# Edge-aggregating graph layers with softmax attention and a binary-tree feed-forward

A Trainium2 kernel in raw Bass, and a series of changes to it. Each change is traced through the code, then its result is given.

Each engine has a `Lane` that queues instructions in source order; a marked instruction adds one to the lane's semaphore, and `do` returns the pair on which later instructions wait. After transposing indices and weights, the kernel runs a softmax attention whose products pass through the eight banks of `ps`. Edges are then taken in 33 groups of 625 with three slots: VectorE builds one-hot rows in `hot`, ScalarE and GpSimd split the features into three bf16 parts, and TensorE accumulates adjacency counts and edge sums in PSUM, with `s_hot`, `s_esp` and `s_hotfree` as handshakes. Three graph layers follow, in which TensorE, VectorE and ScalarE step through five node tiles under the semaphores in `L`. A tree feed-forward then streams weight matrices through `ring`, and the sync queue stores the result.

## The inputs

The reference program's inputs, by name, type and shape:

~~~text
x: float32 [625, 256]
src: int32 [20625]
dst: int32 [20625]
edge_attr_64: float32 [20625, 64]
L0_gnn_Wn: float32 [3, 256, 256]
L0_gnn_bn: float32 [3, 256]
L0_gnn_We: float32 [3, 64, 256]
L0_gnn_be: float32 [3, 256]
L0_gnn_Wc: float32 [3, 512, 256]
L0_gnn_bc: float32 [3, 256]
L0_gnn_gamma: float32 [3, 256]
L0_gnn_beta: float32 [3, 256]
L0_mix_t: float32 [4]
L0_mix_w_qkv: float32 [256, 384]
L0_mix_mem_kv: float32 [2, 4, 32, 4]
L0_mix_w_out: float32 [128, 256]
L0_mix_b_out: float32 [256]
L0_mix_g_out: float32 [256]
L0_mix_g_pre: float32 [256]
L0_ffn_w1s: float32 [255, 256]
L0_ffn_b1s: float32 [255]
L0_ffn_w2s: float32 [255, 256, 256]
L0_ffn_b2s: float32 [255, 256]
~~~

## The kernel

This version passes the check below. Parts that the changes do not touch are left out, as marked.

~~~python
import numpy as np
import concourse.bass as bass
from concourse import mybir
from contextlib import ExitStack
F32 = mybir.dt.float32
BF16 = mybir.dt.bfloat16
F16 = mybir.dt.float16
I32 = mybir.dt.int32
ALU = mybir.AluOpType
ACT = mybir.ActivationFunctionType
AX = mybir.AxisListType
N = 625
D = 256
TP = 125
NT = N // TP
DE = 64
E = 20625
EC = 5
NG = E // (TP * EC)
NL = 3
H, DH, MEM = 4, 32, 4
HID = H * DH
LEVELS = 8
NODES = 2 ** LEVELS - 1
LEAVES = 2 ** (LEVELS - 1)
WIN = 128
NW = 5
R = NW * WIN
RES = 3
NRES = 2 ** RES - 1
RING = 12
NLHS = 3
EPS_LN = 1e-5
EPS_NORM = 1e-12
UNITS = [2 ** l + NW - 1 for l in range(LEVELS)]
BASE = [sum(UNITS[:l]) for l in range(LEVELS + 1)]
U = BASE[-1]
U_RES = BASE[RES]
class Lane:
    def __init__(self, sem):
        self.sem, self.n, self.queue = sem, 0, []
    def do(self, make, *after, mark=True):
        def emit(eng):
            for sem, value in after:
                eng.wait_ge(sem, value)
            ins = make(eng)
            if mark:
                ins.then_inc(self.sem, 1)
        self.queue.append(emit)
        self.n += mark
        return (self.sem, self.n)
    def run(self, emit):
        self.queue.append(emit)
def graph_layer(nc, x, src, dst, edge, Wn, bn, We, be, Wc, bc, gamma, beta, w_qkv, mem_kv, w_out, b_out, g_out,
                g_pre, w1s, b1s, w2s, b2s, out):
    ctx = ExitStack()
    with ctx:
        def sem(name):
            return ctx.enter_context(nc.semaphore(name))
        def sb(name, shape, dt=F32):
            return ctx.enter_context(nc.sbuf_tensor(name, shape, dt))
# ... lines 62 to 90 left out
        nid = sb("nid", [128, U])
        idxT = sb("idxT", [TP, 2, EC, NG])
        tiles_i = sb("tiles_i", [1, 2, NG], I32)
        reg_edge = sb("reg_edge", [128, NG * EC * DE])
        reg_hot = sb("reg_hot", [128, 9600])
        reg_mat = sb("reg_mat", [128, NT * N])
        reg_ring = sb("reg_ring", [128, RING * 2 * D])
        esplit = sb("esplit", [TP, 3, 3, EC * DE], BF16)
        def part(region, at, p, *dims):
            n = int(np.prod(dims))
            names = "abcd"[:len(dims)]
            flat = region[0:p, at:at + n]
            if len(dims) == 1:
                return flat
            return flat.rearrange(f"p ({' '.join(names)}) -> p {' '.join(names)}", **dict(zip(names, dims)))
        xin_flat = xin[:, :, :].rearrange("p t d -> p (t d)")
        erest = xin_flat[:, 0:3 * EC * DE].rearrange("p (b c) -> p b c", b=3)
        ET = xin_flat[0:66, 0:N]
        rows = xin_flat[0:9, 0:R]
        W12_flat = W12[:, :, :, :].rearrange("p k l d -> p (k l d)")
        gwT = W12_flat[:, 0:2 * N].rearrange("p (k t) -> p k t", k=2)
        xsT = W12_flat[:, 2 * N:2 * N + 2 * R].rearrange("p (k r) -> p k r", k=2)
        sel = part(reg_hot, 8320, 9, 9, 128)
        e_all = part(reg_edge, 0, TP, NG, EC * DE)
        AT = part(reg_edge, 0, TP, NT, N)
        Ec = part(reg_edge, 3125, TP, NL, NT, D)
        z1 = part(reg_edge, 6965, TP, NT, D)
        z2 = part(reg_edge, 8245, TP, NT, D)
        xhat = part(reg_hot, 0, TP, NT, D)
        y = part(reg_hot, 1280, TP, NT, D)
        xs = part(reg_edge, 0, 128, 2, LEVELS * R)
        hot = reg_hot[0:TP, :].bitcast(BF16).rearrange("p (b j c r) -> p b j c r", b=3, j=2, c=EC)
        qkv = part(reg_hot, 0, TP, NT, 3 * HID)
        Ek = part(reg_hot, 1920, TP, NT, HID)
        qT = part(reg_hot, 2560, HID, N)
        mo = part(reg_hot, 3185, TP, NT, D)
        xx = part(reg_hot, 4465, TP, NT, D)
        small = reg_hot[:, 5745:5745 + 1500]
        sq = part(reg_hot, 0, TP, NT, D)
        nrow = reg_hot[:, 0:LEVELS * R].bitcast(I32).rearrange("p (l r) -> p l r", l=LEVELS)
        nrow_flat = reg_hot[:, 0:LEVELS * R].bitcast(I32)
        Pm = part(reg_hot, 5120, TP, NT, R)
        idxf = part(reg_hot, 0, NG, 2, N)
        idxi = reg_hot[0:NG, 1250:2500].bitcast(I32).rearrange("p (j e) -> p j e", j=2)
        WnT = part(reg_mat, 0, 128, 2, NL, D)
        lhs_e = part(reg_mat, 1536, 128, 2, NL, 66)
        lhs_n = part(reg_mat, 1932, 128, 2, NL, 66)
        A = part(reg_mat, 0, TP, NT, N)
        PmT = part(reg_mat, 0, 128, NW, N)
        wn = part(reg_ring, 0, 128, 2, NL, D)
        wc = part(reg_ring, 1536, 128, 4, NL, D)
        we = part(reg_ring, 4608, DE, NL, D)
        wq = part(reg_ring, 5376, 128, 2, 3 * HID)
        ring = part(reg_ring, 0, 128, RING, 2, D)
        w1 = sb("w1", [128, 2, D])
        wo = sb("wo", [HID, D])
        gpT = sb("gpT", [128, 2])
        bnT = sb("bnT", [128, 2, NL])
        beT = sb("beT", [128, 2, NL])
        bcr = sb("bcr", [1, NL, D])
        e65 = sb("e65", [1, 66])
        bd = sb("bd", [HID, HID])
        mk = sb("mk", [HID, MEM])
        mkT = sb("mkT", [MEM, HID])
        mvT = sb("mvT", [MEM, HID])
        E_sb = sb("E_sb", [TP, NT, 66])
        ps = ctx.enter_context(nc.psum_tensor("ps", [128, 8, 512], F32))
        ps_flat = ps[:, :, :].rearrange("p b c -> p (b c)")
        V, S, G, T = Lane(sem("v_done")), Lane(sem("s_done")), Lane(sem("g_done")), Lane(sem("t_done"))
        Y = Lane(sem("y_unused"))
        def load(lane, name, to, frm, slow=False):
            s = sem(f"in_{name}")
            def emit(eng):
                eng.dma_start(to, frm, allow_slow_non_contiguous=slow).then_inc(s, 16)
            lane.run(emit)
            return (s, 16)
        def mm(to, lhsT, rhs, start, stop, *after, mark=False):
            return T.do(lambda e: e.matmul(to, lhsT, rhs, start=start, stop=stop, skip_group_check=True),
                        *after, mark=mark)
        def tr(to, frm, k, *after, mark=False):
            return T.do(lambda e: e.transpose(to, frm, ident[0:k, 0:k]), *after, mark=mark)
        groups = "(g e) -> g e"
        t_src = load(Y, "src", idxi[:, 0, :], src.rearrange(groups, g=NG))
        t_dst = load(Y, "dst", idxi[:, 1, :], dst.rearrange(groups, g=NG))
        t_x = load(Y, "x", xin[:, :, :], x.rearrange("(t p) d -> p t d", p=TP))
        t_wq = load(Y, "wq", wq, w_qkv.rearrange("(k p) d -> p k d", p=128))
        t_wn = [load(Y, f"wn{l}", wn[:, :, l, :], Wn[l].rearrange("(k p) d -> p k d", p=128)) for l in range(NL)]
# ... lines 178 to 181 left out
        for q in range(3):
            part_e = edge[q * per * EC * TP:(q + 1) * per * EC * TP, :]
            t_e.append(load(Y, f"e{q}", e_all[:, q * per:(q + 1) * per, :],
                            part_e.rearrange("(g p c) f -> p g (c f)", g=per, c=EC)))
        t_w1 = [load(Y, "w1a", w1[:, 0, :], w1s[0:128, :]), load(Y, "w1b", w1[0:127, 1, :], w1s[128:NODES, :])]
        t_b2 = [load(Y, "b2a", b2t[:, 0, :], b2s[0:128, :]), load(Y, "b2b", b2t[0:127, 1, :], b2s[128:NODES, :])]
# ... lines 188 to 212 left out
        t_be = G.do(lambda e: e.affine_select(out=below[:, :], in_=below[:, :], compare_op=ALU.is_gt, fill=0.0,
                                              base=0, pattern=[[1, TP]], channel_multiplier=-1), g0)
        row0 = sb("row0", [128, 1])
        t_row = G.do(lambda e: e.iota(row0[:, :], [[0, 1]], base=0, channel_multiplier=1,
# ... lines 217 to 223 left out
        t_onef = G.do(lambda e: e.memset(ones[:, :], 1.0))
        t_zero = G.do(lambda e: e.memset(zeros_b[:, :], 0.0))
        t_lz = G.do(lambda e: e.memset(reg_mat[:, 1536:1536 + 792], 0.0))
        g0 = G.do(lambda e: e.memset(e65[:, :], 0.0))
        t_e65 = G.do(lambda e: e.memset(e65[:, 65:66], 1.0), g0)
        g0 = G.do(lambda e: e.memset(bd[:, :], 0.0))
        for h in range(H):
            t_bd = g0 = G.do(lambda e, h=h: e.memset(bd[h * DH:(h + 1) * DH, h * DH:(h + 1) * DH], DH ** -0.5), g0)
        i0 = V.do(lambda e: e.tensor_copy(idxf, idxi), t_src, t_dst)
        lim = small[0:NG, 0:2]
        tl = small[0:NG, 2:4]
        v0 = V.do(lambda e: e.tensor_reduce(out=lim[:, 0:1], in_=idxf[:, 1, :], axis=AX.X, op=ALU.min), i0)
        v0 = V.do(lambda e: e.tensor_reduce(out=lim[:, 1:2], in_=idxf[:, 1, :], axis=AX.X, op=ALU.max), i0)
        v0 = V.do(lambda e: e.tensor_scalar(tl[:, 0:1], lim[:, 0:1], float(TP), None, ALU.is_ge), v0)
        v0 = V.do(lambda e: e.tensor_scalar(tl[:, 1:2], lim[:, 1:2], float(TP), 1.0, ALU.is_ge, ALU.add), v0)
        for k in range(2, NT):
            v0 = V.do(lambda e, k=k: e.scalar_tensor_tensor(out=tl, in0=lim, scalar=float(k * TP), in1=tl,
                                                            op0=ALU.is_ge, op1=ALU.add), v0)
        for j in range(2):
            for c in range(EC):
                tr(ps[0:TP, 0, (j * EC + c) * NG:(j * EC + c + 1) * NG],
                   idxf[:, j, :].rearrange("g (p c) -> g c p", c=EC)[:, c, :], NG, t_id, i0)
        tr(ps[0:1, 1, 0:NG], tl[:, 0:1], NG, v0)
        p_idx = tr(ps[0:1, 1, NG:2 * NG], tl[:, 1:2], NG, mark=True)
        t_idx = V.do(lambda e: e.tensor_copy(idxT[:, :, :, :].rearrange("p j c g -> p (j c g)"),
                                             ps[0:TP, 0, 0:2 * EC * NG]), p_idx)
        t_til = V.do(lambda e: e.tensor_copy(tiles_i[:, :, :].rearrange("p j g -> p (j g)"), ps[0:1, 1, 0:2 * NG]))
        idx_free = t_til
# ... lines 252 to 304 left out
        for k in range(2):
            tr(ps[:, 0, k * 256:k * 256 + 128], w1[:, 0, k * 128:(k + 1) * 128], 128, t_w1[0], t_idx)
            p = tr(ps[:, 0, k * 256 + 128:k * 256 + 255], w1[0:127, 1, k * 128:(k + 1) * 128], 127, t_w1[1], mark=True)
        t_w1T = S.do(lambda e: e.copy(w1T[:, :, 0:NODES], ps[:, 0, :].rearrange("p (k n) -> p k n", k=2)[:, :, 0:NODES]),
                     p)
        def to_feature_major(frm, to, banks, when, free_at):
            done = []
            for i in range(NT):
                b = banks[i % 2]
                for k in range(2):
                    p = tr(ps[:, b, k * TP:(k + 1) * TP], frm[:, i, k * 128:(k + 1) * 128], TP, when[i],
                           *(done[i - 2:i - 1] if i >= 2 else free_at), mark=(k == 1))
                done.append(S.do(lambda e, i=i, b=b: e.copy(to[:, :, i * TP:(i + 1) * TP],
                                                            ps[:, b, 0:2 * TP].rearrange("p (k t) -> p k t", k=2)), p))
            return done
        for k in range(2):
            t_wqg = V.do(lambda e, k=k: e.tensor_scalar(wq[:, k, :], wq[:, k, :], gpT[:, k:k + 1], None, ALU.mult),
                         t_wq, t_gp)
        t_xnT = to_feature_major(xn, hT, (2, 3), t_xn, [ev[1], ev[2]])
        ss = small[0:TP, 8:8 + NT]
        nrm = small[0:TP, 16:16 + NT]
        s16 = small[0:TP, 24:24 + NT]
        for i in range(NT):
            a = S.do(lambda e, i=i: e.activation(mo[:, i, :], xn[:, i, :], ACT.Square, accum_out=ss[:, i:i + 1]), t_xn[i],
                     idx_free)
        a = S.do(lambda e: e.activation(nrm, ss, ACT.Sqrt), a)
        a = V.do(lambda e: e.tensor_scalar(nrm, nrm, EPS_NORM, float(1.0 / np.sqrt(D)), ALU.max, ALU.mult), a)
        t_s16 = V.do(lambda e: e.reciprocal(s16, nrm), a)
        t_xx = G.do(lambda e: e.tensor_tensor(xx, xin[:, :, :], xn[:, :, :], ALU.add), t_xn[-1], idx_free, t_bd)
        q_ev = []
        for i in range(NT):
            b = 4 + i % 2
            for k in range(2):
                p = mm(ps[0:TP, b, 0:3 * HID], hT[:, k, i * TP:(i + 1) * TP], wq[:, k, :], k == 0, k == 1, t_wqg,
                       t_xnT[i], free[4], free[5], *(q_ev[i - 2:i - 1]), mark=(k == 1))
            q_ev.append(S.do(lambda e, i=i, b=b: e.activation(qkv[:, i, :], ps[0:TP, b, 0:3 * HID], ACT.Copy,
                                                              scale=s16[:, i:i + 1]), p, t_s16, idx_free))
        km = small[:, 32:36]
        for i in range(NT):
            b, c = (6, i) if i < 4 else (7, 0)
            p = tr(ps[:, b, c * TP:(c + 1) * TP], qkv[:, i, HID:2 * HID], TP, q_ev[i], s_we, t_raug, mark=True)
        V.do(lambda e: e.tensor_reduce(out=km[:, 0:1], in_=ps[:, 6, 0:4 * TP], axis=AX.X, op=ALU.max), p)
        V.do(lambda e: e.tensor_reduce(out=km[:, 1:2], in_=ps[:, 7, 0:TP], axis=AX.X, op=ALU.max))
# ... lines 348 to 350 left out
        a = V.do(lambda e: e.tensor_scalar(kdiag, ident[:, :], km[:, 3:4], None, ALU.mult), a, t_id)
        p_kmax = mm(ps[:, 0, 0:HID], ones[:, :], kdiag, True, True, a, t_onef, t_w1T, mark=True)
        qv = qkv[:, :, 0:HID].rearrange("p t (h d) -> p t h d", h=H)
        qs = small[0:TP, 176:176 + NT * H]
        qb = qs.rearrange("p (t h) -> p t h", t=NT).unsqueeze(3).broadcast_to([TP, NT, H, DH])
        a = V.do(lambda e: e.tensor_reduce(out=qs.rearrange("p (t h) -> p t h", t=NT), in_=qv, axis=AX.X, op=ALU.max),
                 q_ev[-1])
        a = V.do(lambda e: e.tensor_tensor(qv, qv, qb, ALU.subtract), a)
        a = S.do(lambda e: e.activation(qkv[:, :, 0:HID], qkv[:, :, 0:HID], ACT.Exp), a)
        Em = small[0:MEM, 200:200 + HID]
        V.do(lambda e: e.tensor_tensor(Em, mkT[:, :], ps[0:MEM, 0, 0:HID], ALU.subtract), p_kmax, t_mkT)
        v1 = V.do(lambda e: e.tensor_tensor(Ek, qkv[:, :, HID:2 * HID],
                                            ps[0:TP, 0, 0:HID].unsqueeze(1).broadcast_to([TP, NT, HID]), ALU.subtract),
                  p_kmax, idx_free)
        S.do(lambda e: e.activation(Em, Em, ACT.Exp), v1)
        s_E = S.do(lambda e: e.activation(Ek, Ek, ACT.Exp))
        a = V.do(lambda e: e.tensor_reduce(out=qs.rearrange("p (t h) -> p t h", t=NT), in_=qv, axis=AX.X, op=ALU.add),
                 a)
        a = V.do(lambda e: e.reciprocal(qs, qs), a)
        v_q = V.do(lambda e: e.tensor_tensor(qv, qv, qb, ALU.mult), a)
        for i in range(NT):
            mm(ps[:, 1, 0:HID], qkv[:, i, 2 * HID:], Ek[:, i, :], i == 0, False, s_E, t_til)
        p_ctx = mm(ps[:, 1, 0:HID], mvT[:, :], Em, False, True, t_mvT, mark=True)
        for i in range(NT):
            mm(ps[:, 2, 0:1], Ek[:, i, :], ones[0:TP, 0:1], i == 0, False, t_xnT[-1], t_xnT[-2])
        p_ks = mm(ps[:, 2, 0:1], Em, ones[0:MEM, 0:1], False, True, mark=True)
        ctxm = small[:, 340:340 + HID]
        rks = small[:, 330:331]
        a1 = V.do(lambda e: e.tensor_tensor(ctxm, ps[:, 1, 0:HID], bd[:, :], ALU.mult), p_ctx, t_bd)
        a2 = V.do(lambda e: e.reciprocal(rks, ps[:, 2, 0:1]), p_ks)
        p = mm(ps[:, 3, 0:D], ctxm, wo[:, :], True, True, a1, t_wo, mark=True)
        ctxw = small[:, 480:480 + D]
        v_cw = V.do(lambda e: e.tensor_scalar(ctxw, ps[:, 3, 0:D], rks, None, ALU.mult), p, a2)
        for i in range(NT):
            b, c = (4, i) if i < 4 else (5, 0)
            p = tr(ps[:, b, c * TP:(c + 1) * TP], qkv[:, i, 0:HID], TP, v_q, q_ev[-1], mark=True)
        S.do(lambda e: e.copy(qT[:, 0:4 * TP], ps[:, 4, 0:4 * TP]), p, idx_free)
        s_qT = S.do(lambda e: e.copy(qT[:, 4 * TP:], ps[:, 5, 0:TP]))
        ss2 = small[0:TP, 740:740 + NT]
        v_mo = []
        for i in range(NT):
            b = 6 + i % 2
            p = mm(ps[0:TP, b, 0:D], qT[:, i * TP:(i + 1) * TP], ctxw, True, True, s_qT, v_cw, *(v_mo[i - 2:i - 1]),
                   mark=True)
            v_mo.append(V.do(lambda e, i=i, b=b: e.tensor_tensor(mo[:, i, :], ps[0:TP, b, 0:D], bout_b[:, :], ALU.add),
                             p, t_bo))
            a = S.do(lambda e, i=i: e.activation(sq[:, i, :], mo[:, i, :], ACT.Square, accum_out=ss2[:, i:i + 1]), v_mo[i])
        a = S.do(lambda e: e.activation(ss2, ss2, ACT.Sqrt), a)
        a = V.do(lambda e: e.tensor_scalar(ss2, ss2, EPS_NORM, float(1.0 / np.sqrt(D)), ALU.max, ALU.mult), a)
        a = V.do(lambda e: e.reciprocal(ss2, ss2), a)
        for i in range(NT):
            b2 = V.do(lambda e, i=i: e.scalar_tensor_tensor(out=mo[:, i, :], in0=mo[:, i, :], scalar=ss2[:, i:i + 1],
                                                            in1=gout_b[:, :], op0=ALU.mult, op1=ALU.mult), a, t_go)
        t_acc = V.do(lambda e: e.tensor_tensor(acc[:, :, :], mo, xx, ALU.add), b2, t_xx)
        s_hot, s_hotfree, s_hi, s_r1, s_mid, s_esp = (sem(n) for n in
                                                     ("hot", "hotfree", "ehi", "erest1", "emid", "esplit"))
        for b in range(8):
            p_z = mm(ps[:, b, :], zeros_b[:, 0:128], zeros_b[:, :], True, True, t_zero, t_acc, s_qT, t_xnT[-1],
                     t_raug, mark=True)
        def edges_pe(e):
            e.sem_inc(s_hotfree, 3)
            with e.Fori(0, NG // 3) as it:
                for b in range(3):
                    g = it * 3 + b
                    lo = e.value_load(tiles_i[0:1, 0, bass.ds(g, 1)], min_val=0, max_val=NT - 1)
                    hi = e.value_load(tiles_i[0:1, 1, bass.ds(g, 1)], min_val=1, max_val=NT)
                    with e.Fori(lo, hi) as t:
                        e.wait_ge(s_hot, g + 1)
                        e.wait_ge(s_esp, g + 1)
                        for c in range(EC):
                            lhsT = hot[:, b, 1, c, bass.ds(t * TP, TP)]
                            e.matmul(ps_flat[0:TP, bass.ds(t * 512, 512)], lhsT, hot[:, b, 0, c, 0:512],
                                     start=False, stop=False, skip_group_check=True)
                            e.matmul(ps_flat[0:TP, bass.ds(t * 256 + 2560, N - 512)], lhsT, hot[:, b, 0, c, 512:N],
                                     start=False, stop=False, skip_group_check=True)
                            for q in range(3):
                                e.matmul(ps_flat[0:TP, bass.ds(t * 256 + 2560 + N - 512, DE)], lhsT,
                                         esplit[:, b, q, c * DE:(c + 1) * DE],
                                         start=False, stop=False, skip_group_check=True)
                    e.drain().then_inc(s_hotfree, 1)
        T.run(lambda e: e.wait_ge(*t_til))
        T.run(edges_pe)
        edges_done = (s_hotfree, 3 + NG)
        def edges_dve(e):
            e.wait_ge(*p_z)
            with e.Fori(0, NG // 3) as it:
                for b in range(3):
                    g = it * 3 + b
                    e.wait_ge(s_hotfree, g + 1)
                    for j in range(2):
                        for c in range(EC):
                            ins = e.tensor_scalar(hot[:, b, j, c, :], iota[0:TP, :], idxT[:, j, c, bass.ds(g, 1)],
                                                  None, ALU.is_equal)
                    ins.then_inc(s_hot, 1)
        V.run(lambda e: e.wait_ge(*t_io))
        V.run(lambda e: e.wait_ge(*t_idx))
        V.run(edges_dve)
        def edges_act(e):
            for q in range(3):
                e.wait_ge(*t_e[q])
            with e.Fori(0, NG // 3) as it:
                for b in range(3):
                    g = it * 3 + b
                    e.wait_ge(s_hotfree, g + 1)
                    e.copy(esplit[:, b, 0, :], e_all[:, bass.ds(g, 1), :].rearrange("p o c -> p (o c)")).then_inc(s_hi, 1)
                    e.wait_ge(s_r1, g + 1)
                    e.copy(esplit[:, b, 1, :], erest[:, b, :]).then_inc(s_mid, 1)
        S.run(edges_act)
        def edges_pool(e):
            with e.Fori(0, NG // 3) as it:
                for b in range(3):
                    g = it * 3 + b
                    e.wait_ge(s_hi, g + 1)
                    e.tensor_tensor(erest[:, b, :], e_all[:, bass.ds(g, 1), :].rearrange("p o c -> p (o c)"),
                                    esplit[:, b, 0, :], ALU.subtract).then_inc(s_r1, 1)
                    e.wait_ge(s_mid, g + 1)
                    e.tensor_tensor(esplit[:, b, 2, :], erest[:, b, :], esplit[:, b, 1, :],
                                    ALU.subtract).then_inc(s_esp, 1)
        G.run(edges_pool)
        for t in range(NT):
            a = S.do(lambda e, t=t: e.activation(A[:, t, 0:512], ps[0:TP, t, :], ACT.Copy,
                                                 accum_out=cnt[:, 0, t:t + 1]), edges_done)
        s_A = a
        tail = ps_flat[0:TP, 2560:2560 + NT * 256].rearrange("p (t c) -> p t c", t=NT)
        V.do(lambda e: e.tensor_copy(A[:, :, 512:N], tail[:, :, 0:N - 512]), edges_done)
        v_A = V.do(lambda e: e.tensor_reduce(out=cnt[:, 1, :], in_=tail[:, :, 0:N - 512], axis=AX.X, op=ALU.add))
        a = V.do(lambda e: e.tensor_tensor(cnt[:, 2, :], cnt[:, 0, :], cnt[:, 1, :], ALU.add), v_A, s_A)
        a2 = V.do(lambda e: e.tensor_scalar(cnt[:, 3, :], cnt[:, 2, :], 1.0, None, ALU.max), a)
        v_rc = V.do(lambda e: e.reciprocal(rc[:, :], cnt[:, 3, :]), a2)
        a = V.do(lambda e: e.tensor_tensor(E_sb[:, :, 0:DE], tail[:, :, N - 512:N - 512 + DE],
                                           rc[:, :].unsqueeze(2).broadcast_to([TP, NT, DE]), ALU.mult), v_rc)
        a = V.do(lambda e: e.tensor_tensor(E_sb[:, :, 64], rc[:, :], cnt[:, 2, :], ALU.mult), v_rc)
        v_E = V.do(lambda e: e.memset(E_sb[:, :, 65:66], 1.0))
        at_ev = []
        for j in range(NT):
            b = 2 * (j % 2)
            for i in range(NT):
                to = ps[0:TP, b, i * TP:(i + 1) * TP] if i < 4 else ps[0:TP, b + 1, 0:TP]
                p = tr(to, A[:, i, j * TP:(j + 1) * TP], TP, s_A, v_A, *(at_ev[j - 2:j - 1]), mark=(i == NT - 1))
            S.do(lambda e, j=j, b=b: e.copy(AT[:, j, 0:4 * TP], ps[0:TP, b, 0:4 * TP]), p)
            at_ev.append(S.do(lambda e, j=j, b=b: e.copy(AT[:, j, 4 * TP:], ps[0:TP, b + 1, 0:TP])))
        t_AT = at_ev[-1]
        for i in range(NT):
# ... lines 494 to 498 left out
        for i in range(NT):
            ET_i = ET[:, i * TP:(i + 1) * TP]
            mm(ps[0:TP, 6, :], ET_i, rhs_aug[:, 0:2, :].rearrange("p l d -> p (l d)"), True, True, v_ET,
               *(ec_ev[-1:]))
            p = mm(ps[0:TP, 7, 0:D], ET_i, rhs_aug[:, 2, :], True, True, mark=True)
            V.do(lambda e, i=i: e.tensor_copy(Ec[:, 0:2, i, :], ps[0:TP, 6, :].rearrange("p (l d) -> p l d", l=2)), p)
            ec_ev.append(V.do(lambda e, i=i: e.tensor_copy(Ec[:, 2, i, :], ps[0:TP, 7, 0:D])))
        t_Ec = ec_ev[-1]
        L = {n: sem(f"l_{n}") for n in ("z1", "z2", "z1e", "z2e", "a", "y", "st", "ag", "v", "r", "sq", "xh", "t", "hT", "gb")}
        gb = sb("gb", [128, 2, 2])
        tick = sb("tick", [TP, 1])
        def layer_pe(e, it, last):
            for i in range(NT):
                if i == 0:
                    e.wait_ge(L["hT"], it * NT + NT)
                for n, half, b in (("z1", 0, i % 2), ("z2", 1, 2 + i % 2)):
                    if i >= 2:
                        e.wait_ge(L[n + "e"], it * NT + (i - 1))
                    for k in range(2):
                        ins = e.matmul(ps[0:TP, b, 0:D], hT[:, k, i * TP:(i + 1) * TP],
                                       W12[:, k, bass.ds(it, 1), half * D:(half + 1) * D].rearrange("p o d -> p (o d)"),
                                       start=(k == 0), stop=(k == 1))
                    ins.then_inc(L[n], 1)
            def back(i):
                e.wait_ge(L["xh"], it * NT + i + 1)
                if i >= 2:
                    e.wait_ge(L["hT"], it * NT + NT + (i - 1))
                for k in range(2):
                    ins = e.transpose(ps[:, 6 + i % 2, k * TP:(k + 1) * TP], xhat[:, i, k * 128:(k + 1) * 128],
                                      ident[0:TP, 0:TP])
                ins.then_inc(L["t"], 1)
            for i in range(NT):
                if i == 0:
                    e.wait_ge(L["z2e"], it * NT + NT)
                if i >= 2:
                    e.wait_ge(L["y"], it * NT + (i - 1))
                for j in range(NT):
                    ins = e.matmul(ps[0:TP, 4 + i % 2, 0:D], AT[:, j, i * TP:(i + 1) * TP], z2[:, j, :],
                                   start=(j == 0), stop=(j == NT - 1))
                ins.then_inc(L["a"], 1)
                if i >= 3 and not last:
                    back(i - 3)
            if not last:
                for i in range(NT - 3, NT):
                    back(i)
        def layer_dve(e, it):
            for i in range(NT):
                e.wait_ge(L["z1"], it * NT + i + 1)
                e.tensor_tensor(z1[:, i, :], ps[0:TP, i % 2, 0:D],
                                Ec[:, bass.ds(it, 1), i, :].rearrange("p o d -> p (o d)"), ALU.add).then_inc(L["z1e"], 1)
            def stats_of(i):
                e.wait_ge(L["a"], it * NT + i + 1)
                if i == 0:
                    e.wait_ge(L["z1e"], it * NT + NT)
                e.scalar_tensor_tensor(out=y[:, i, :], in0=ps[0:TP, 4 + i % 2, 0:D], scalar=rc[:, i:i + 1],
                                       in1=z1[:, i, :], op0=ALU.mult, op1=ALU.add).then_inc(L["y"], 1)
                e.wait_ge(L["y"], it * NT + i + 1)
                e.bn_stats(stats[:, i, :], y[:, i, :]).then_inc(L["st"], 1)
                e.wait_ge(L["st"], it * NT + i + 1)
                e.tensor_copy(tick[:, :], stats[:, i, 0:1])
                e.bn_aggr(mv[:, i, :], stats[:, i, :]).then_inc(L["ag"], 1)
                e.wait_ge(L["ag"], it * NT + i + 1)
                e.tensor_scalar(rv[:, 0, i:i + 1], mv[:, i, 1:2], EPS_LN, None, ALU.add).then_inc(L["v"], 1)
                e.wait_ge(L["v"], it * NT + i + 1)
                e.reciprocal(rv[:, 1, i:i + 1], rv[:, 0, i:i + 1]).then_inc(L["r"], 1)
            def scale(i):
                e.wait_ge(L["sq"], it * NT + i + 1)
                e.tensor_scalar(xhat[:, i, :], y[:, i, :], mv[:, i, 0:1], rstd[:, i:i + 1], ALU.subtract,
                                ALU.mult).then_inc(L["xh"], 1)
            for i in range(NT):
                stats_of(i)
                if i >= 1:
                    scale(i - 1)
            scale(NT - 1)
        def layer_act(e, it, last):
            for i in range(NT):
                e.wait_ge(L["z2"], it * NT + i + 1)
                e.copy(z2[:, i, :], ps[0:TP, 2 + i % 2, 0:D]).then_inc(L["z2e"], 1)
            if not last:
                e.copy(gb[:, 0, :], gT[:, :, bass.ds(it, 1)].rearrange("p k o -> p (k o)"))
                e.copy(gb[:, 1, :], bT[:, :, bass.ds(it, 1)].rearrange("p k o -> p (k o)")).then_inc(L["gb"], 1)
            def relu(i):
                if i == 0:
                    e.wait_ge(L["gb"], it + 1)
                e.wait_ge(L["t"], it * NT + i + 1)
                for k in range(2):
                    ins = e.activation(hT[:, k, i * TP:(i + 1) * TP], ps[:, 6 + i % 2, k * TP:(k + 1) * TP], ACT.Relu,
                                       bias=gb[:, 1, k:k + 1], scale=gb[:, 0, k:k + 1])
                ins.then_inc(L["hT"], 1)
            for i in range(NT):
                e.wait_ge(L["r"], it * NT + i + 1)
                e.activation(rstd[:, i:i + 1], rv[:, 1, i:i + 1], ACT.Sqrt).then_inc(L["sq"], 1)
                if i >= 3 and not last:
                    relu(i - 3)
            if not last:
                for i in range(NT - 3, NT):
                    relu(i)
        def layers(lane, start, body):
            def emit(e):
                start(e)
                with e.Fori(0, NL - 1) as it:
                    body(e, it, False)
                body(e, NL - 1, True)
            lane.run(emit)
        def start_pe(e):
            for w in (t_AT, t_Ec, t_W12, *t_xnT):
                e.wait_ge(*w)
            e.sem_inc(L["hT"], NT)
        def start_act(e):
            for k in range(2):
                e.wait_ge(*vec["g", k])
                e.wait_ge(*vec["b", k])
        layers(T, start_pe, layer_pe)
        layers(V, lambda e: e.wait_ge(*t_Ec), lambda e, it, last: layer_dve(e, it))
        layers(S, start_act, layer_act)
        t_x1 = []
# ... lines 615 to 770 left out
            def unit(u, b):
                off = e.value_load(tabs[0:1, 0, bass.ds(u, 1)], min_val=0, max_val=LEVELS * R - WIN)
                e.wait_ge(s_use, u + 1)
                e.scalar_tensor_tensor(out=lhs[:, b, :, :],
                                       in0=nrow_flat[:, bass.ds(off, WIN)].unsqueeze(1).broadcast_to([128, 2, WIN]),
                                       scalar=nid[:, bass.ds(u, 1)], in1=xs[:, :, bass.ds(off, WIN)],
                                       op0=ALU.is_equal, op1=ALU.mult).then_inc(s_lhs, 1)
# ... lines 778 to 788 left out
            def unit(u, b, rhs, *waits):
                wo_ = e.value_load(tabs[0:1, 1, bass.ds(u, 1)], min_val=0, max_val=(NW - 1) * D)
                e.wait_ge(s_lhs, u + 1)
                for s, v in waits:
                    e.wait_ge(s, v)
                for k in range(2):
                    ins = e.matmul(ps_flat[:, bass.ds(wo_, D)], lhs[:, b, k, :], rhs(k), start=False, stop=False,
                                   skip_group_check=True)
                ins.then_inc(s_use, 1)
            res_flat = w_res[:, :, :, :].rearrange("p n k d -> p (n k d)")
            def resident(u, b):
                at = e.value_load(tabs[0:1, 3, bass.ds(u, 1)], min_val=0, max_val=(NRES - 1) * 2 * D)
                unit(u, b, lambda k: res_flat[:, bass.ds(at + k * D, D)])
# ... lines 802 to 816 left out
        def units_load(e):
            e.wait_ge(*t_tab)
            e.wait_ge(*t_raug)
            e.wait_ge(*q_ev[-1])
            def fill(v, b):
                n = e.value_load(tabs[0:1, 2, bass.ds(v + U_RES, 1)], min_val=0, max_val=NODES - 1)
                e.wait_ge(s_use, v + (U_RES - RING + 1 + NLHS))
                e.dma_start(ring[:, b, :, :],
                            w2s[bass.ds(n, 1), :, :].rearrange("o (k p) d -> p (o k) d", p=128)).then_inc(s_ring[b], 16)
            def first(v, b):
                n = e.value_load(tabs[0:1, 2, bass.ds(v + U_RES, 1)], min_val=0, max_val=NODES - 1)
                e.dma_start(ring[:, b, :, :],
                            w2s[bass.ds(n, 1), :, :].rearrange("o (k p) d -> p (o k) d", p=128)).then_inc(s_ring[b], 16)
            for b in range(RING):
                first(b, b)
# ... lines 832 to 867 left out
        def store(e):
            for i in range(NT):
                e.wait_ge(*f_ev[i])
                e.dma_start(out_v[:, i, :], fin[:, i, :]).then_inc(s_out, 16)
            e.wait_ge(s_out, 16 * NT)
        Y.run(store)
        block = ctx.enter_context(nc.Block())
        for name, lane in (("sync", Y), ("gpsimd", G), ("scalar", S), ("vector", V), ("tensor", T)):
            def program(eng, lane=lane):
                for emit in lane.queue:
                    emit(eng)
            {"sync": block.sync, "gpsimd": block.gpsimd, "scalar": block.scalar, "vector": block.vector,
             "tensor": block.tensor}[name](program)
_INS = ["x", "src", "dst", "edge_attr_64", "L0_gnn_Wn", "L0_gnn_bn", "L0_gnn_We", "L0_gnn_be", "L0_gnn_Wc", "L0_gnn_bc",
        "L0_gnn_gamma", "L0_gnn_beta", "L0_mix_w_qkv", "L0_mix_mem_kv", "L0_mix_w_out", "L0_mix_b_out",
        "L0_mix_g_out", "L0_mix_g_pre", "L0_ffn_w1s", "L0_ffn_b1s", "L0_ffn_w2s", "L0_ffn_b2s"]
def kernel(**inputs):
# ... lines 885 to 890 left out
    for name in _INS:
        a = _np.ascontiguousarray(inputs[name])
        arrays[f"in_{name}_dram"] = a
        args.append(nc.dram_tensor(f"in_{name}_dram", a.shape, _mybir.dt.from_np(a.dtype), kind="ExternalInput").ap())
    out = nc.dram_tensor("out_0_dram", (N, D), F32, kind="ExternalOutput").ap()
# ... lines 896 to 899 left out
~~~

## The check

Each version is built for the chip and then run in the instruction-level simulator with its race detector on. The run must end, and the outputs must be finite and agree with the reference within bounds. A version can fail by a data race (a PSUM bank conflict among them), a semaphore race, a deadlock, NaN or inf, wrong values, a read of memory that it has not written, or a refusal by the build. The simulator fills memory that was never written with NaN and refuses most reads of bytes that still belong to an earlier tile.

## Change 1, to the kernel above

~~~diff
--- before.py
+++ after.py
@@ -555,7 +555,6 @@
                 e.wait_ge(L["y"], it * NT + i + 1)
                 e.bn_stats(stats[:, i, :], y[:, i, :]).then_inc(L["st"], 1)
                 e.wait_ge(L["st"], it * NT + i + 1)
-                e.tensor_copy(tick[:, :], stats[:, i, 0:1])
                 e.bn_aggr(mv[:, i, :], stats[:, i, :]).then_inc(L["ag"], 1)
                 e.wait_ge(L["ag"], it * NT + i + 1)
                 e.tensor_scalar(rv[:, 0, i:i + 1], mv[:, i, 1:2], EPS_LN, None, ALU.add).then_inc(L["v"], 1)
@@ -574,16 +573,11 @@
             for i in range(NT):
                 e.wait_ge(L["z2"], it * NT + i + 1)
                 e.copy(z2[:, i, :], ps[0:TP, 2 + i % 2, 0:D]).then_inc(L["z2e"], 1)
-            if not last:
-                e.copy(gb[:, 0, :], gT[:, :, bass.ds(it, 1)].rearrange("p k o -> p (k o)"))
-                e.copy(gb[:, 1, :], bT[:, :, bass.ds(it, 1)].rearrange("p k o -> p (k o)")).then_inc(L["gb"], 1)
             def relu(i):
-                if i == 0:
-                    e.wait_ge(L["gb"], it + 1)
                 e.wait_ge(L["t"], it * NT + i + 1)
                 for k in range(2):
                     ins = e.activation(hT[:, k, i * TP:(i + 1) * TP], ps[:, 6 + i % 2, k * TP:(k + 1) * TP], ACT.Relu,
-                                       bias=gb[:, 1, k:k + 1], scale=gb[:, 0, k:k + 1])
+                                       bias=bT[:, k, bass.ds(it, 1)], scale=gT[:, k, bass.ds(it, 1)])
                 ins.then_inc(L["hT"], 1)
             for i in range(NT):
                 e.wait_ge(L["r"], it * NT + i + 1)
~~~

The change removes the `tick` copy between `bn_stats` and `bn_aggr`, and drops the `gb` staging copies so that `relu` takes `bias` and `scale` straight from `bT` and `gT` at `bass.ds(it, 1)`. Two things are to be checked: whether the wait on `L["st"]` alone makes `stats` complete before `bn_aggr` reads it, and whether the slices of `gT` and `bT` are loaded, valid per-partition operands for each `it`.

`bn_stats` writes `stats[:, i, :]` and carries `.then_inc(L["st"], 1)`. It is issued five times a layer over three layers, so its count is `it * NT + i + 1`, from 1 to 15. VectorE executes `e.wait_ge(L["st"], it * NT + i + 1)`, the same number, directly before `bn_aggr`. An increment attached to an engine instruction fires at its completion, and such a wait makes a same-engine read-after-write safe. `tick` only received a copy of one column and is no operand of `bn_aggr`, so the statistics have landed without it.

`start_act` waits on `vec["g", k]` and `vec["b", k]` for both `k` before ScalarE begins any layer. `gb[:, 1, k:k + 1]` held `bT` at `k` and `it`; `bT[:, k, bass.ds(it, 1)]` is that same 128-by-1 column, and `gT` likewise, a form that ACTIVATE takes for scale and bias. `relu` runs only inside `Fori(0, NL - 1)`, so `it` is 0 or 1, the same indices that the `gb` copies used. The increment of `L["gb"]` and its wait go together, so no wait is left unserved.

Verdict: it passes the check.

Result: the version passed the check.

## Change 2, to the kernel above

~~~diff
--- before.py
+++ after.py
@@ -164,6 +164,9 @@
                 eng.dma_start(to, frm, allow_slow_non_contiguous=slow).then_inc(s, 16)
             lane.run(emit)
             return (s, 16)
+        def wait_alone(eng, name, value):
+            eng.wait_ge(name, value)
+            eng.wait_ge(*t_io)
         def mm(to, lhsT, rhs, start, stop, *after, mark=False):
             return T.do(lambda e: e.matmul(to, lhsT, rhs, start=start, stop=stop, skip_group_check=True),
                         *after, mark=mark)
@@ -228,7 +231,7 @@
         t_e65 = G.do(lambda e: e.memset(e65[:, 65:66], 1.0), g0)
         g0 = G.do(lambda e: e.memset(bd[:, :], 0.0))
         for h in range(H):
-            t_bd = g0 = G.do(lambda e, h=h: e.memset(bd[h * DH:(h + 1) * DH, h * DH:(h + 1) * DH], DH ** -0.5), g0)
+            t_bd = G.do(lambda e, h=h: e.memset(bd[h * DH:(h + 1) * DH, h * DH:(h + 1) * DH], DH ** -0.5), g0)
         i0 = V.do(lambda e: e.tensor_copy(idxf, idxi), t_src, t_dst)
         lim = small[0:NG, 0:2]
         tl = small[0:NG, 2:4]
~~~

The change adds an uncalled helper, `wait_alone`, and makes the four block memsets of `bd` wait on the zero memset alone instead of on one another. Two things are to be checked: whether the four memsets write disjoint blocks of `bd`, each ordered after the zero memset, and whether the wait on `t_bd` before `ctxm` is computed covers all four of them.

With `DH` = 32 the four slices of `bd` cover partitions and columns 0 to 31, 32 to 63, 64 to 95 and 96 to 127. `g0` now stays the pair of the memset of the whole of `bd`, and every block memset waits on it, so no block is written before its zeros are complete. The blocks share no byte and no partition, so their order among themselves does not matter, and no two Q7 cores meet on one partition.

`t_bd` is the pair of the fourth memset, and each of the four adds one to the Pool lane's semaphore. The Trainium skill, "GPSIMD Engine Reference", says that each core starts an instruction after finishing its share of the one before, and that an instruction completes when all eight cores are done. Completions therefore follow queue order, and the count in `t_bd` stands for all four blocks. `a1` waits on `p_ctx, t_bd` before reading `bd`, and `t_xx` waits on `t_bd` too. `wait_alone` queues nothing by being defined.

Verdict: it passes the check.

Result: the version passed the check.

## Change 3, to the kernel above

~~~diff
--- before.py
+++ after.py
@@ -358,9 +358,9 @@
         a = V.do(lambda e: e.tensor_tensor(qv, qv, qb, ALU.subtract), a)
         a = S.do(lambda e: e.activation(qkv[:, :, 0:HID], qkv[:, :, 0:HID], ACT.Exp), a)
         Em = small[0:MEM, 200:200 + HID]
-        V.do(lambda e: e.tensor_tensor(Em, mkT[:, :], ps[0:MEM, 0, 0:HID], ALU.subtract), p_kmax, t_mkT)
+        V.do(lambda e: e.tensor_tensor(Em, mkT[:, :], ps[0:MEM, 4, 0:HID], ALU.subtract), p_kmax, t_mkT)
         v1 = V.do(lambda e: e.tensor_tensor(Ek, qkv[:, :, HID:2 * HID],
-                                            ps[0:TP, 0, 0:HID].unsqueeze(1).broadcast_to([TP, NT, HID]), ALU.subtract),
+                                            ps[0:TP, 4, 0:HID].unsqueeze(1).broadcast_to([TP, NT, HID]), ALU.subtract),
                   p_kmax, idx_free)
         S.do(lambda e: e.activation(Em, Em, ACT.Exp), v1)
         s_E = S.do(lambda e: e.activation(Ek, Ek, ACT.Exp))
~~~

The change makes the two subtractions that produce `Em` and `Ek` read their PSUM operand from bank 4 instead of bank 0. Two things are to be checked: whether bank 4 holds the product marked by `p_kmax` when `Em` and `Ek` are computed, and whether these reads of bank 4 are ordered against every other write and read of that bank.

`p_kmax` comes from `mm(ps[:, 0, 0:HID], ones[:, :], kdiag, True, True, a, t_onef, t_w1T, mark=True)`: it spreads `km[:, 3:4]` over every partition of bank 0. Bank 4 was last written by the projection, `b = 4 + i % 2`, at i = 4. Its columns 0 to 127 hold the queries of nodes 500 to 624, not yet scaled by `s16`. The subtractions therefore take from each key a value that differs by partition.

The projection precedes `p_kmax` on TensorE, which completes matmuls in program order, and the key transposes between them wait on every `q_ev[i]`, so ScalarE's reads of bank 4 are over. The next writes of the bank, the query transposes, wait on `v_q`, queued on VectorE behind both subtractions. The order holds and every byte read was written; the contents are wrong.

A shift equal for all nodes cancels between `p_ctx` and `p_ks`, whose reciprocal is `rks`. A shift that varies by partition reweights the nodes, so `ctxw` and the output take wrong values.

Verdict: it gives wrong values.

Result: the version gave wrong values.

~~~text
output 0 (625, 256): relative error 2.417e-01 (under 2e-2 is asked for); farthest at (9, 244): 2.28812313079834 for 17.784761428833008
~~~

## Change 4, to the kernel above

~~~diff
--- before.py
+++ after.py
@@ -333,10 +333,10 @@
         t_xx = G.do(lambda e: e.tensor_tensor(xx, xin[:, :, :], xn[:, :, :], ALU.add), t_xn[-1], idx_free, t_bd)
         q_ev = []
         for i in range(NT):
-            b = 4 + i % 2
+            b = i % 2
             for k in range(2):
                 p = mm(ps[0:TP, b, 0:3 * HID], hT[:, k, i * TP:(i + 1) * TP], wq[:, k, :], k == 0, k == 1, t_wqg,
-                       t_xnT[i], free[4], free[5], *(q_ev[i - 2:i - 1]), mark=(k == 1))
+                       t_xnT[i], t_til, *(q_ev[i - 2:i - 1]), mark=(k == 1))
             q_ev.append(S.do(lambda e, i=i, b=b: e.activation(qkv[:, i, :], ps[0:TP, b, 0:3 * HID], ACT.Copy,
                                                               scale=s16[:, i:i + 1]), p, t_s16, idx_free))
         km = small[:, 32:36]
~~~

The change moves the `qkv` projection from PSUM banks 4 and 5 to banks 0 and 1, and replaces its waits on `free[4]` and `free[5]` by `t_til`. Two things are to be checked: whether all earlier reads of banks 0 and 1, `t_w1T` included, finish before the projection writes them, and whether later writes of banks 4 and 5 remain ordered after `free[4]` and `free[5]`.

Bank 0 was read for `t_idx` on VectorE and for `t_w1T` on ScalarE, bank 1 for `t_til` on VectorE. The first projection matmul waits on `t_wqg`, a VectorE count above `t_til`, and on `t_xnT[i]`, a ScalarE count above `t_w1T`. The Trainium skill, "TensorE: Matmul & The Clock Gate", calls both queues strict FIFO, so these reads, and any other read queued before those counts on either engine, are finished. Inside the loop tiles i and i - 2 share a bank, and `q_ev[i - 2:i - 1]` puts the write after the read. `p_kmax` and `p_ctx`, which write banks 0 and 1 next, stand on TensorE behind key transposes that wait on all five `q_ev[i]`.

Banks 4 and 5 are written next by the query transposes, which wait on `v_q` and `q_ev[-1]`. GpSimd and DMA cannot touch PSUM, so the reads behind `free[4]` and `free[5]` belong to VectorE or ScalarE, queued above the projection. `v_q` and `q_ev[-1]` are later counts on those two lanes, so the order remains.

Verdict: it passes the check.

Result: the version passed the check.

## Change 5, to the kernel above

~~~diff
--- before.py
+++ after.py
@@ -389,8 +389,8 @@
         ss2 = small[0:TP, 740:740 + NT]
         v_mo = []
         for i in range(NT):
-            b = 6 + i % 2
-            p = mm(ps[0:TP, b, 0:D], qT[:, i * TP:(i + 1) * TP], ctxw, True, True, s_qT, v_cw, *(v_mo[i - 2:i - 1]),
+            b = i % 2
+            p = mm(ps[0:TP, b, 0:D], qT[:, i * TP:(i + 1) * TP], ctxw, True, True, s_qT, v_cw, a1, a2, *(v_mo[i - 2:i - 1]),
                    mark=True)
             v_mo.append(V.do(lambda e, i=i, b=b: e.tensor_tensor(mo[:, i, :], ps[0:TP, b, 0:D], bout_b[:, :], ALU.add),
                              p, t_bo))
@@ -405,8 +405,8 @@
         s_hot, s_hotfree, s_hi, s_r1, s_mid, s_esp = (sem(n) for n in
                                                      ("hot", "hotfree", "ehi", "erest1", "emid", "esplit"))
         for b in range(8):
-            p_z = mm(ps[:, b, :], zeros_b[:, 0:128], zeros_b[:, :], True, True, t_zero, t_acc, s_qT, t_xnT[-1],
-                     t_raug, mark=True)
+            p_z = mm(ps[:, b, :], zeros_b[:, 0:128], zeros_b[:, :], True, True, t_zero, t_acc, s_qT, t_W12, t_raug, t_w1T,
+                     mark=True)
         def edges_pe(e):
             e.sem_inc(s_hotfree, 3)
             with e.Fori(0, NG // 3) as it:
~~~

The change moves the `mo` projection from banks 6 and 7 to banks 0 and 1 with waits on `a1` and `a2`, and replaces `t_xnT[-1]` by `t_W12` and `t_w1T` in the zeroing matmuls. Two things are to be checked: whether all earlier reads of banks 0 and 1 finish before the projection writes, and whether the waits before `p_z` are reachable and cover every reader of all eight banks.

Bank 0 is read by ScalarE for `t_w1T` and by VectorE for `t_idx`, `Em` and `Ek`; bank 1 is read by VectorE for `t_til` and `a1`. The projection waits on `s_qT`, a ScalarE count above `t_w1T`, and on `v_cw`, a VectorE count above all the others. The next ScalarE instruction waits on `v_mo[0]` and the next VectorE one on the projection itself, so neither can make up a missing count. Those reads are finished, and tiles sharing a bank are ordered by `v_mo[i - 2:i - 1]`.

`mm` receives `t_W12` and `t_w1T` as pairs returned by earlier calls, and lanes emit in source order, so these waits point back and close no circle. Banks 0 and 1 are last read for `v_mo`, bank 2 for `a2`, bank 3 for `v_cw`, and banks 6 and 7 for `km`, all VectorE work before `t_acc`. Banks 4 and 5 are last read by the two copies that end in `s_qT`. `t_xnT[-1]` is a lower count than `s_qT` on the same lane, so all eight banks stay covered.

Verdict: it passes the check.

Result: the version passed the check.
